# A change to a kernel

A Trainium2 kernel in raw Bass. Each change is traced through the code before it is run; then its result is given, and at the end why.

## The inputs

From the reference program:

~~~python
kernel_name = 'mk_seq_postln_d1_jaxref_r8_743b20'
~~~

The reference program's inputs, by name, type and shape:

~~~text
L0_attn_hidden_states: float32 [1, 1024, 512]
L0_attn_w_q: float32 [512, 4096]
L0_attn_w_k: float32 [512, 1024]
L0_attn_w_v: float32 [512, 1024]
L0_attn_w_o: float32 [4096, 512]
L0_attn_w_lq: float32 [512, 128]
L0_attn_w_lk: float32 [128, 4096]
L0_attn_w_lv: float32 [512, 4096]
L0_attn_w_lo: float32 [4096, 512]
L0_ffn_route_w: float32 [8, 512]
L0_ffn_A: float32 [8, 16, 512]
L0_ffn_Bw: float32 [8, 512, 16]
~~~

## The kernel

This version passes the check below. Parts that the changes do not touch are left out, as marked.

~~~python
from contextlib import ExitStack
import numpy as np
import concourse.bass as bass
from concourse import mybir
P = 128
F32 = mybir.dt.float32
F32R = mybir.dt.float32r
BF16 = mybir.dt.bfloat16
ALU = mybir.AluOpType
ACT = mybir.ActivationFunctionType
AX = mybir.AxisListType
S, D = 1024, 512
H, KVH, HD = 32, 8, 128
E, R = 8, 16
GROUPS = KVH
PAIRS = 2
CT = D // P
ST = S // P
HALF = HD // 2
EPS = 1e-5
MASKED = -1e30
STEPS = 4
TILES = STEPS * ST
CHUNKS = TILES // 2
LONG_BANKS = ((0, 1),)
SHORT_BANK = 2
T_BANKS = (3, 4, 5)
O_BANKS = (6, 7)
O_LAG_LONG = 3
PV_SHORT = 3
PV_SPLIT = True
PV_SHORT_BEFORE = False
ACT_ORDER = 'hoe'
DVE_ORDER = 'lmro'
HL = 0
LL = 1
OL = 0
R_LAG = 3
EARLY = 2
EARLY_E = 2
EARLY_R = 2
MID = 1
FIRST_STEP = 2
FIRST_AT = 5
T_LAG = 3
HEAD = {TILES - 2 + T_LAG: (0, 1), TILES + T_LAG: (2,)}
P_BUFS = 4
RAW_SLOTS = 3
SEED = 1
RAW_COLS = 1024
LOADS = ("q0", "kv", "lv0", "oa0", "ob0", "q1", "lv1", "oa1", "ob1")
POOL_LO = ("q0", "kv", "lv0", "q1", "lv1")
OUT_PARTS = (("ob", 0, 512, 1536), ("oa", 0, 1024, 0), ("ob", 512, 512, 1024))
OUT_AFTER = (CHUNKS - FIRST_AT, CHUNKS - 3, CHUNKS - 1)
STEP_WEIGHTS = ((2, 0), (2, 512), (2, 1536), (3, 1024))
UNITS = (
    [x for t in range(ST) for x in (("ql", t), ("kv", t))] + [("lv", x) for x in range(ST // 2)],
    [("ql", t) for t in range(ST)] + [("lv", x) for x in range(ST // 2)],
)
ROPES = tuple(sum(k != "lv" for k, _ in u) for u in UNITS)
LN_TILES = ST // 2
ORDER = (4, 3, 5, 2, 6, 1, 7, 0)
OUT_ORDER = tuple(2 * (ORDER[n] // 2) + x for n in (2, 3, 6, 7) for x in range(2))
BANKS = 4
def chunk_after(n):
    return n // 4 * 2 + n % 2, n // ST, ORDER[n % ST] // 2
PV_BEFORE, PV_AFTER, O_SLOT = {}, {}, {}
for _n in range(TILES):
    if _n % 4 == 2 and not PV_SPLIT:
        PV_AFTER.setdefault(_n + 1 + T_LAG, []).append((_n, 0, 2 * (ORDER[_n % ST] // 2) + 2))
        O_SLOT[_n + O_LAG_LONG + T_LAG] = _n
    elif _n % 4 == 2:
        _blocks = 2 * (ORDER[_n % ST] // 2) + 2
        PV_AFTER.setdefault(_n + 1 + T_LAG, []).append((_n, 0, _blocks // 2))
        PV_BEFORE.setdefault(_n + 2 + T_LAG, []).append((_n, _blocks // 2, _blocks))
        O_SLOT[_n + O_LAG_LONG + T_LAG] = _n
    if _n % 4 == 3:
        (PV_BEFORE if PV_SHORT_BEFORE else PV_AFTER).setdefault(_n + PV_SHORT + T_LAG, []).append((_n, 0, 2 * (ORDER[_n % ST] // 2) + 2))
        O_SLOT[_n + PV_SHORT + 1 + T_LAG] = _n
SLOTS = TILES + T_LAG + PV_SHORT + 2
def turned_at(pair, u):
    last = ROPES[pair] + 1
    if R_LAG == 3 and u == last:
        return (u - 3, u - 2)
    return (u - R_LAG,) if R_LAG <= u <= last else ()
def part_of_pt(n):
    i = ORDER[n % ST]
    return n % 2, 4 if i < 2 else 0, P * (i % 2)
def blocks_of(n):
    i = ORDER[n % ST]
    return [(0, min(i, 3) + 1)] + ([(4, i + 1)] if i > 3 else [])
UNITS_BEFORE = [sum(len(blocks_of(t)) for t in range(n)) for n in range(TILES + 1)]
T_UNITS = UNITS_BEFORE[-1]
SCORE_BANKS = [(SHORT_BANK,) if n % 2 else LONG_BANKS[n // 2 % len(LONG_BANKS)] for n in range(TILES)]
def last_user(n, bank):
    return max((t for t in range(n) if bank in SCORE_BANKS[t]), default=None)
def block_kernel(nc, xT, x, wlq, wq, wkv, wlk, wlv, wo, cos, sin, route_a, bwT, out):
    with ExitStack() as ctx:
        def sb(name, shape, dt=F32):
            return ctx.enter_context(nc.sbuf_tensor(name, shape, dt))
        def sem(name):
            return ctx.enter_context(nc.semaphore(name))
        ps = ctx.enter_context(nc.psum_tensor("ps", [P, 8, 512], F32))
# ... lines 104 to 106 left out
        v_hi, v_lo = sb("v_hi", [P, ST, HD], F32R), sb("v_lo", [P, ST, HD], F32R)
        ql_hi, ql_lo = sb("ql_hi", [P, 4, S], F32R), sb("ql_lo", [P, 4, S], F32R)
        lv_hi, lv_lo = sb("lv_hi", [P, 2, ST, HD], F32R), sb("lv_lo", [P, 2, ST, HD], F32R)
        o_hi, o_lo = sb("o_hi", [P, 2, S], F32R), sb("o_lo", [P, 2, S], F32R)
        pt_hi, pt_lo = sb("pt_hi", [P, 2, ST * 256], F32R), sb("pt_lo", [P, 2, ST * 256], F32R)
# ... lines 112 to 115 left out
        acc = sb("acc", [P, ST, D])
# ... lines 117 to 120 left out
        stats = sb("stats", [P, ST, 8])
# ... lines 122 to 126 left out
        def parts(name):
            half, at, n = {"q": (0, 0, 1024), "kv": (0, 1024, 1024), "lv": (1, 0, 1024)}[name.rstrip("01")]
            return pt_hi[:, half, at:at + n], pt_lo[:, half, at:at + n]
        q_w = [p.rearrange("p (c n) -> p c n", c=CT) for p in parts("q")]
        kv_w = [p.rearrange("p (c n) -> p c n", c=CT) for p in parts("kv")]
        lv_w = [p.rearrange("p (c n) -> p c n", c=CT) for p in parts("lv")]
        names = """x_in tab_in wlq_in res_in wlk_in ffn_in const_made x_hi_made x_lo_made wlq_hi_made wlq_lo_made
            lq_mm lq_hi_made lq_lo_made w_hi w_lo_pool wo_hi wo_lo wlk_hi_made wlk_lo_made
            ql_mm kv_mm lv_mm v_hi_made v_lo_made lv_hi_made lv_lo_made
            rope_mul rope_add rope_t rope_hi rope_lo
            scored maxed exped inverted normed turned pt_hi_made pt_lo_made pv_mm o_hi_made o_lo_made
            out_mm out_added ln_chain x1_made x1_turned x1T_made logits_mm route_chain wh_made wh_turned whT_made
            y_mm y_added ln2_chain ve_made root_made ve2_made root2_made finished stored""".split()
        q = {n: sem(n) for n in names}
        raw_in = [sem(f"raw_in{i}") for i in range(RAW_SLOTS)]
        def per_pair(g, pair, n, k):
            return g * (PAIRS * n) + (pair * n + k)
        def rope_base(g, pair, k):
            return g * sum(ROPES) + (pair * ROPES[0] + k)
        def load_landed(eng, g, name):
            i = LOADS.index(name)
            per_slot = len(LOADS) // RAW_SLOTS
            eng.wait_ge(raw_in[i % RAW_SLOTS], g * (16 * per_slot) + 16 * (i // RAW_SLOTS + 1))
        def output_weights(part, pair):
            name, at, n, to = OUT_PARTS[part]
            return (raw_of(f"{name}{pair}")[:, at:at + n], pt_hi[:, 1, to:to + n], pt_lo[:, 1, to:to + n])
        def raw_of(name):
            return raw[:, LOADS.index(name) % RAW_SLOTS, :]
        def scores_of(n):
            banks, w = SCORE_BANKS[n], P * (ORDER[n % ST] + 1)
            return ps[:, banks[0]:banks[-1] + 1:max(1, banks[-1] - banks[0]), 0:w // len(banks)]
        block = ctx.enter_context(nc.Block())
        @block.sync
        def _(sp):
            sp.dma_start(acc[:].rearrange("p t n -> p (t n)"), xT).then_inc(q["x_in"], 16)
            sp.dma_start(probs[:, 0, 0:512], wlq).then_inc(q["wlq_in"], 16)
            sp.dma_start(cos_sb[:], cos).then_inc(q["tab_in"], 16)
            sp.dma_start(sin_sb[:], sin).then_inc(q["tab_in"], 16)
            sp.wait_ge(q["x_lo_made"], CT)
            sp.dma_start(acc[:], x).then_inc(q["res_in"], 16)
            with sp.Fori(0, GROUPS) as g:
                for pair in range(PAIRS):
                    sp.wait_ge(q["wlk_lo_made"], SEED + per_pair(g, pair, 1, 0))
                    sp.dma_start(wlk_raw[:], wlk[g, pair]).then_inc(q["wlk_in"], 16)
                    for i, name in enumerate(LOADS):
                        if (i >= LOADS.index("q1")) != bool(pair):
                            continue
                        before = LOADS[i - RAW_SLOTS]
                        now = int(i >= RAW_SLOTS)
                        if before in POOL_LO:
                            n = POOL_LO.index(before) + 1
                            sp.wait_ge(q["w_lo_pool"], SEED + g * len(POOL_LO) + (n if now else 0))
                        else:
                            n = int(before[-1]) * 3 + (2 if before[:2] == "oa" else 3)
                            sp.wait_ge(q["wo_lo"], SEED + g * (PAIRS * 3) + (n if now else 0))
                        kind = name.rstrip("01")
                        src = {"q": lambda: wq[g, pair], "kv": lambda: wkv[g], "lv": lambda: wlv[g, pair],
                               "oa": lambda: wo[g, pair, 0], "ob": lambda: wo[g, pair, 1]}[kind]()
                        sp.dma_start(raw_of(name), src).then_inc(raw_in[i % RAW_SLOTS], 16)
            sp.wait_ge(q["wo_lo"], SEED + GROUPS * PAIRS * len(OUT_PARTS))
            sp.wait_ge(q["w_lo_pool"], SEED + GROUPS * len(POOL_LO))
            sp.dma_start(raw[:, 0, 0:CT * (E + E * R)], route_a).then_inc(q["ffn_in"], 16)
            sp.dma_start(raw[:, 1, 0:D], bwT).then_inc(q["ffn_in"], 16)
            for t in range(ST):
                sp.wait_ge(q["finished"], t + 1)
                sp.dma_start(out[:, t, :], acc[:, t, :]).then_inc(q["stored"], 16)
            sp.wait_ge(q["stored"], 16 * ST)
        @block.tensor
        def _(pe):
            def three(dst, hi_lo_a, hi_lo_b, first, last=False):
                (ah, al), (bh, bl) = hi_lo_a, hi_lo_b
                pe.matmul(dst, ah, bh, start=first, stop=False, skip_group_check=True)
                pe.matmul(dst, ah, bl, start=False, stop=False, skip_group_check=True)
                return pe.matmul(dst, al, bh, start=False, stop=last, skip_group_check=True)
            def x_tile(c, t):
                return [a[:, c, P * t:P * t + P] for a in (x_hi, x_lo)]
            def latent_query():
                pe.wait_ge(q["x_lo_made"], CT)
                pe.wait_ge(q["wlq_lo_made"], 1)
                for n in range(2):
                    for c in range(CT):
                        mm = three(ps[:, 4 + n, :],
                                   [a[:, 0, P * c:P * c + P] for a in (pt_hi, pt_lo)],
                                   [a[:, c, 512 * n:512 * n + 512] for a in (x_hi, x_lo)], c == 0, c == CT - 1)
                    mm.then_inc(q["lq_mm"], 1)
            def unit(g, pair, u, rows=(0, 1)):
                kind, t = UNITS[pair][u]
                bank = 4 + u % BANKS
                if u >= BANKS and rows[0] == 0:
                    k0, t0 = UNITS[pair][u - BANKS]
                    if k0 == "ql":
                        n = sum(k != "lv" for k, _ in UNITS[pair][:u - BANKS + 1])
                        pe.wait_ge(q["rope_mul"], rope_base(g, pair, n))
                    elif k0 == "kv":
                        pe.wait_ge(q["v_lo_made"], g * ST + (t0 + 1))
# ... lines 222 to 244 left out
            def turn_roped(g, pair, r):
                pe.wait_ge(q["rope_add"], rope_base(g, pair, r + 1))
                if r == 0:
                    pe.wait_ge(q["out_added"], SEED + per_pair(g, pair, ST, 0))
                else:
                    if r >= 2:
                        pe.wait_ge(q["rope_lo"], rope_base(g, pair, r - 1))
                n = 4 if UNITS[pair][r][0] == "ql" else 1
                for b in range(n):
                    mm = pe.transpose(ps[:, r % 2, P * b:P * b + P], probs[:, r % P_BUFS, P * b:P * b + P], ident[:])
                mm.then_inc(q["rope_t"], 1)
            def scores(g, pair, n):
                i = ORDER[n % ST]
                a, latent = divmod(n // ST, 2)
                if n == 0:
                    pe.wait_ge(q["rope_lo"], rope_base(g, pair, ROPES[pair]))
                keys = (ql_hi[:, 2 + a, :], ql_lo[:, 2 + a, :]) if latent else (k_hi[:], k_lo[:])
                lhs = [w[:, a, P * i:P * i + P] for w in (ql_hi, ql_lo)]
                w = P * (i + 1) // len(SCORE_BANKS[n])
                for x, bank in enumerate(SCORE_BANKS[n]):
                    last = last_user(n, bank)
                    if last is not None:
                        pe.wait_ge(q["exped"], per_pair(g, pair, TILES, last + 1))
                    mm = three(ps[:, bank, 0:w], lhs, [t[:, w * x:w * x + w] for t in keys], True)
                pe.matmul(ps[:, bank, w - P:w], ident_b[:], mask_b[:], start=False, stop=True,
                          skip_group_check=True).then_inc(q["scored"], 1)
            def turn_probs(g, pair, n):
                pe.wait_ge(q["normed"], per_pair(g, pair, TILES, n + 1))
                for x, (b0, b1) in enumerate(blocks_of(n)):
                    u = UNITS_BEFORE[n] + x
                    if u >= len(T_BANKS):
                        pe.wait_ge(q["pt_lo_made"], per_pair(g, pair, T_UNITS, u - len(T_BANKS) + 1))
                    elif T_BANKS[u] >= 4:
                        pe.wait_ge(q["lv_lo_made"], per_pair(g, pair, 4, T_BANKS[u] - 3))
                    for b in range(b0, b1):
                        mm = pe.transpose(ps[:, T_BANKS[u % len(T_BANKS)], P * (b - b0):P * (b - b0) + P],
                                          probs[:, n % P_BUFS, P * b:P * b + P], ident[:])
                    mm.then_inc(q["turned"], 1)
            def with_values(g, pair, n, j0, j1):
                m, step, c = chunk_after(n)
                a, latent = divmod(step, 2)
                last = 2 * c + 1
                half, first, _ = part_of_pt(n)
                if j0 == 0:
                    pe.wait_ge(q["pt_lo_made"], per_pair(g, pair, T_UNITS, UNITS_BEFORE[n + 1]))
                    if m == 0:
                        pe.wait_ge(q["lv_lo_made"], per_pair(g, pair, 4, 4))
                    if m >= len(O_BANKS):
                        pe.wait_ge(q["o_lo_made"], per_pair(g, pair, CHUNKS, m - len(O_BANKS) + 1))
                vals = [w[:, a] for w in (lv_hi, lv_lo)] if latent else [v_hi[:], v_lo[:]]
                for j in range(j0, j1):
                    q0 = P if j == last else 0
                    at = 256 * (first + j)
                    mm = three(ps[:, O_BANKS[m % len(O_BANKS)], 256 * (m % 2) + q0:256 * (m % 2) + 256], [w[:, j, :] for w in vals],
                               [w[:, half, at + q0:at + 256] for w in (pt_hi, pt_lo)], j == 0, j == last)
                if j1 == last + 1:
                    mm.then_inc(q["pv_mm"], 1)
            def outputs(g, pair, y, head=False):
                t = OUT_ORDER[y]
                early = y < sum(map(len, HEAD.values()))
                if head:
                    pe.wait_ge(q["exped"], per_pair(g, pair, TILES, TILES - (y < 2)))
                    pe.wait_ge(q["wo_lo"], SEED + per_pair(g, pair, len(OUT_PARTS), 1))
                    pe.wait_ge(q["o_lo_made"], per_pair(g, pair, CHUNKS, (FIRST_STEP + 1) * ST // 2))
                else:
                    pe.wait_ge(q["o_lo_made"], per_pair(g, pair, CHUNKS, 3 * ST // 2 + y // 2 + 1))
                if y >= 4:
                    pe.wait_ge(q["out_added"], SEED + per_pair(g, pair, ST, y - 3))
                for step in (FIRST_STEP,) if head else (0, 1, 3) if early else (2, 0, 1, 3):
                    a, latent = divmod(step, 2)
                    lhs = [w[:, a, P * t:P * t + P] for w in ((ql_hi, ql_lo) if latent else (o_hi, o_lo))]
                    made, at = STEP_WEIGHTS[step]
                    if y == 0 and not head:
                        pe.wait_ge(q["wo_lo"], SEED + per_pair(g, pair, len(OUT_PARTS), made))
                    mm = three(ps[:, y % 4, :], lhs, [w[:, 1, at:at + D] for w in (pt_hi, pt_lo)],
                               step == FIRST_STEP, step == STEPS - 1)
                if not head:
                    mm.then_inc(q["out_mm"], 1)
            pe.sem_inc(q["pv_mm"], SEED)
            pe.sem_inc(q["out_mm"], SEED)
            latent_query()
            pe.wait_ge(q["lq_lo_made"], 2)
            pe.wait_ge(q["const_made"], 6)
            with pe.Fori(0, GROUPS) as g:
                for pair in range(PAIRS):
# ... lines 330 to 339 left out
                        for r in turned_at(pair, u):
                            turn_roped(g, pair, r)
                    for k in range(SLOTS):
                        if EARLY + MID <= k < TILES:
                            scores(g, pair, k)
                        for y in HEAD.get(k, ()):
                            outputs(g, pair, y, head=True)
                        for n, j0, j1 in PV_BEFORE.get(k, ()):
                            with_values(g, pair, n, j0, j1)
                        if 0 <= k - T_LAG < TILES:
                            turn_probs(g, pair, k - T_LAG)
                        for n, j0, j1 in PV_AFTER.get(k, ()):
                            with_values(g, pair, n, j0, j1)
                    for y in range(ST):
                        outputs(g, pair, y)
            ra = raw[:, 0, 0:CT * (E + E * R)].rearrange("p (c n) -> p c n", c=CT)
            for t in range(ST + 2):
                if t < ST:
# ... lines 358 to 360 left out
                    for c in range(CT):
                        mm = pe.transpose(ps[:, t % 2, P * c:P * c + P], acc[:, t, P * c:P * c + P], ident[:])
                    mm.then_inc(q["x1_turned"], 1)
                if t >= 2:
                    if t == 2:
                        pe.wait_ge(q["ffn_in"], 32)
                        pe.wait_ge(q["out_added"], SEED + GROUPS * PAIRS * ST)
                    pe.wait_ge(q["x1T_made"], t - 1)
# ... lines 369 to 387 left out
        def _(act):
            def hi(dst, src):
                return nc.scalar.activation(dst, src, ACT.Copy)
            def weights_hi(g, name):
                load_landed(act, g, name)
                hi(parts(name)[0], raw_of(name)).then_inc(q["w_hi"], 1)
            def output_hi(g, pair, n):
                m, step, c = chunk_after(n)
                a, latent = divmod(step, 2)
                act.wait_ge(q["pv_mm"], SEED + per_pair(g, pair, CHUNKS, m + 1))
                hi((ql_hi if latent else o_hi)[:, a, 256 * c:256 * c + 256],
                   ps[:, O_BANKS[m % len(O_BANKS)], 256 * (m % 2):256 * (m % 2) + 256]).then_inc(q["o_hi_made"], 1)
                if m in OUT_AFTER:
                    part = OUT_AFTER.index(m)
                    if part < 2:
                        load_landed(act, g, f"{OUT_PARTS[part][0]}{pair}")
                    src, h, _ = output_weights(part, pair)
                    hi(h, src).then_inc(q["wo_hi"], 1)
            def probs_hi(g, pair, n):
                half, first, q0 = part_of_pt(n)
                dst = pt_hi[:, half, :].rearrange("p (j n) -> p j n", j=ST)
                for x, (b0, b1) in enumerate(blocks_of(n)):
                    u = UNITS_BEFORE[n] + x
                    act.wait_ge(q["turned"], per_pair(g, pair, T_UNITS, u + 1))
                    hi(dst[:, first + b0:first + b1, q0:q0 + P],
                       ps[:, T_BANKS[u % len(T_BANKS)], 0:P * (b1 - b0)].rearrange("p (j n) -> p j n", n=P)
                       ).then_inc(q["pt_hi_made"], 1)
            def exponentials(g, pair, n):
                act.wait_ge(q["maxed"], per_pair(g, pair, TILES, n + 1))
                if n >= P_BUFS:
                    act.wait_ge(q["turned"], per_pair(g, pair, T_UNITS, UNITS_BEFORE[n - P_BUFS + 1]))
                dst = probs[:, n % P_BUFS, 0:P * (ORDER[n % ST] + 1)]
                nc.scalar.activation(dst.rearrange("p (b n) -> p b n", b=len(SCORE_BANKS[n])), scores_of(n), ACT.Exp,
                                     bias=neg_max[:, n % 4:n % 4 + 1], scale=1.0,
                                     accum_out=row_sum[:, n % 4:n % 4 + 1]).then_inc(q["exped"], 1)
            xraw = acc[:].rearrange("p t n -> p (t n)").rearrange("p (c n) -> p c n", c=CT)
            act.wait_ge(q["wlq_in"], 16)
            hi(pt_hi[:, 0, 0:512], probs[:, 0, 0:512]).then_inc(q["wlq_hi_made"], 1)
            act.wait_ge(q["x_in"], 16)
            for c in range(CT):
                hi(x_hi[:, c, :], xraw[:, c, :]).then_inc(q["x_hi_made"], 1)
            for n in range(2):
                act.wait_ge(q["lq_mm"], n + 1)
                hi(lq_hi[:, 512 * n:512 * n + 512], ps[:, 4 + n, :]).then_inc(q["lq_hi_made"], 1)
            with act.Fori(0, GROUPS) as g:
                for pair in range(PAIRS):
                    act.wait_ge(q["pv_mm"], SEED + per_pair(g, pair, CHUNKS, 0))
                    act.wait_ge(q["wlk_in"], g * 32 + 16 * (pair + 1))
                    weights_hi(g, f"q{pair}")
                    hi(wlk_hi[:], wlk_raw[:]).then_inc(q["wlk_hi_made"], 1)
                    if pair == 0:
                        weights_hi(g, "kv")
                    act.wait_ge(q["out_mm"], SEED + per_pair(g, pair, ST, 0))
                    weights_hi(g, f"lv{pair}")
                    for u in range(len(UNITS[pair])):
                        if u == len(UNITS[pair]) - 1:
                            for n in range(EARLY_E):
                                exponentials(g, pair, n)
                        if u < len(UNITS[pair]):
                            kind, t = UNITS[pair][u]
                            bank = 4 + u % BANKS
                            if kind == "kv":
                                act.wait_ge(q["rope_mul"], rope_base(g, pair, u + 1))
                                hi(v_hi[:, t, :], ps[:, bank, P:2 * P]).then_inc(q["v_hi_made"], 1)
                            if kind == "lv":
                                act.wait_ge(q["lv_mm"], per_pair(g, pair, 4, t + 1))
                                hi(lv_hi[:, :, 2 * t:2 * t + 2, :].rearrange("p a t d -> p t a d"),
                                   ps[:, bank, :].rearrange("p (t a d) -> p t a d", t=2, a=2)).then_inc(q["lv_hi_made"], 1)
                        for r in turned_at(pair, u):
                            kind, t = UNITS[pair][r]
                            act.wait_ge(q["rope_t"], rope_base(g, pair, r + 1))
                            if kind == "ql":
                                hi(ql_hi[:, :, P * t:P * t + P],
                                   ps[:, r % 2, :].rearrange("p (a n) -> p a n", a=4)).then_inc(q["rope_hi"], 1)
                            else:
                                hi(k_hi[:, P * t:P * t + P], ps[:, r % 2, 0:P]).then_inc(q["rope_hi"], 1)
                    for k in range(SLOTS):
                        for op in ACT_ORDER:
                            if op == "o" and k in O_SLOT:
                                output_hi(g, pair, O_SLOT[k])
                            if op == "h" and 0 <= k - T_LAG - HL < TILES:
                                probs_hi(g, pair, k - T_LAG - HL)
                            if op == "e" and EARLY_E <= k < TILES:
                                exponentials(g, pair, k)
            def roots(signal, made):
                for half in range(2):
                    ts = slice(LN_TILES * half, LN_TILES * (half + 1))
                    act.wait_ge(q[signal], half + 1)
                    nc.scalar.activation(root[:, ts], ve[:, ts], ACT.Sqrt).then_inc(q[made], 1)
            roots("ve_made", "root_made")
            for t in range(ST):
                act.wait_ge(q["x1_turned"], t + 1)
                if t >= 6:
                    act.wait_ge(q["logits_mm"], t - 5)
                nc.scalar.activation(probs[:].rearrange("p b n -> p (b n)")[:, 512 * (t % 6):512 * (t % 6) + 512],
                                     ps[:, t % 2, :], ACT.Copy).then_inc(q["x1T_made"], 1)
            act.wait_ge(q["logits_mm"], ST)
            for t in range(ST):
                act.wait_ge(q["wh_turned"], t + 1)
                if t >= 2:
                    act.wait_ge(q["y_mm"], t - 1)
# ... lines 489 to 496 left out
            def link(ins):
                chain[0] += 1
                ins.then_inc(q["const_made"], 1)
                pool.wait_ge(q["const_made"], chain[0])
# ... lines 501 to 533 left out
        def _(dve):
            def lo(dst, src, h):
                return nc.vector.tensor_tensor(dst, src, h, ALU.subtract)
# ... lines 537 to 569 left out
            def values_lo(g, pair, u):
                kind, t = UNITS[pair][u]
                bank = 4 + u % BANKS
                if kind == "kv":
                    dve.wait_ge(q["v_hi_made"], g * ST + (t + 1))
                    lo(v_lo[:, t, :], ps[:, bank, P:2 * P], v_hi[:, t, :]).then_inc(q["v_lo_made"], 1)
                if kind == "lv":
                    dve.wait_ge(q["lv_hi_made"], per_pair(g, pair, 4, t + 1))
                    lo(lv_lo[:, :, 2 * t:2 * t + 2, :].rearrange("p a t d -> p t a d"),
                       ps[:, bank, :].rearrange("p (t a d) -> p t a d", t=2, a=2),
                       lv_hi[:, :, 2 * t:2 * t + 2, :].rearrange("p a t d -> p t a d")
                       ).then_inc(q["lv_lo_made"], 1)
            def rope_lo(g, pair, r):
                kind, t = UNITS[pair][r]
                dve.wait_ge(q["rope_hi"], rope_base(g, pair, r + 1))
                if kind == "ql":
                    lo(ql_lo[:, :, P * t:P * t + P], ps[:, r % 2, :].rearrange("p (a n) -> p a n", a=4),
                       ql_hi[:, :, P * t:P * t + P]).then_inc(q["rope_lo"], 1)
                else:
                    lo(k_lo[:, P * t:P * t + P], ps[:, r % 2, 0:P], k_hi[:, P * t:P * t + P]
                       ).then_inc(q["rope_lo"], 1)
            def probs_lo(g, pair, n):
                half, first, q0 = part_of_pt(n)
                h, l = (w[:, half, :].rearrange("p (j n) -> p j n", j=ST) for w in (pt_hi, pt_lo))
                for x, (b0, b1) in enumerate(blocks_of(n)):
                    u = UNITS_BEFORE[n] + x
                    dve.wait_ge(q["pt_hi_made"], per_pair(g, pair, T_UNITS, u + 1))
                    lo(l[:, first + b0:first + b1, q0:q0 + P],
                       ps[:, T_BANKS[u % len(T_BANKS)], 0:P * (b1 - b0)].rearrange("p (j n) -> p j n", n=P),
                       h[:, first + b0:first + b1, q0:q0 + P]).then_inc(q["pt_lo_made"], 1)
            def row_max(g, pair, n):
                dve.wait_ge(q["scored"], per_pair(g, pair, TILES, n + 1))
                nc.vector.tensor_reduce(neg_max[:, n % 4:n % 4 + 1], scores_of(n), AX.XY, ALU.max,
                                        negate=True).then_inc(q["maxed"], 1)
            def inverse(g, pair, n):
                dve.wait_ge(q["exped"], per_pair(g, pair, TILES, n + 1))
                nc.vector.reciprocal(inv_sum[:, n % 4:n % 4 + 1], row_sum[:, n % 4:n % 4 + 1]
                                     ).then_inc(q["inverted"], 1)
            def output_lo(g, pair, n):
                m, step, c = chunk_after(n)
                a, latent = divmod(step, 2)
                h, l = (w[:, a, 256 * c:256 * c + 256] for w in ((ql_hi, ql_lo) if latent else (o_hi, o_lo)))
                dve.wait_ge(q["o_hi_made"], per_pair(g, pair, CHUNKS, m + 1))
                lo(l, ps[:, O_BANKS[m % len(O_BANKS)], 256 * (m % 2):256 * (m % 2) + 256], h).then_inc(q["o_lo_made"], 1)
                if m in OUT_AFTER:
                    part = OUT_AFTER.index(m)
                    src, h, l = output_weights(part, pair)
                    dve.wait_ge(q["wo_hi"], per_pair(g, pair, len(OUT_PARTS), part + 1))
                    lo(l, src, h).then_inc(q["wo_lo"], 1)
            with dve.Fori(0, GROUPS) as g:
                for pair in range(PAIRS):
                    for u in range(len(UNITS[pair]) + 1):
                        if u == len(UNITS[pair]):
                            for n in range(EARLY + MID):
                                row_max(g, pair, n)
                            for n in range(EARLY_R):
                                inverse(g, pair, n)
                        if u >= 1:
                            values_lo(g, pair, u - 1)
                        if u < ROPES[pair]:
                            rope(g, pair, u)
                        for r in turned_at(pair, u):
                            rope_lo(g, pair, r)
                    for k in range(SLOTS):
                        for op in DVE_ORDER:
                            if op == "l" and 0 <= k - T_LAG - LL < TILES:
                                probs_lo(g, pair, k - T_LAG - LL)
                            if op == "m" and EARLY + MID <= k < TILES:
                                row_max(g, pair, k)
                            if op == "r" and EARLY_R <= k - 1 < TILES:
                                inverse(g, pair, k - 1)
                            if op == "o" and k - OL in O_SLOT:
                                output_lo(g, pair, O_SLOT[k - OL])
                    for y, t in enumerate(OUT_ORDER):
                        dve.wait_ge(q["out_mm"], SEED + per_pair(g, pair, ST, y + 1))
                        nc.vector.tensor_tensor(acc[:, t, :], ps[:, y % 4, :], acc[:, t, :], ALU.add
                                                ).then_inc(q["out_added"], 1)
            def link(name, count, ins):
                count[0] += 1
                ins.then_inc(q[name], 1)
                dve.wait_ge(q[name], count[0])
            def moments(name, count, t):
                link(name, count, nc.vector.bn_stats(stats[:, t, 0:6], acc[:, t, :]))
                link(name, count, nc.vector.bn_aggr(stats[:, t, 6:8], stats[:, t, 0:6]))
            def var_eps(half, signal):
                ts = slice(LN_TILES * half, LN_TILES * (half + 1))
                nc.vector.tensor_scalar(ve[:, ts], stats[:, ts, 7], EPS, None, ALU.add).then_inc(q[signal], 1)
            def inverse_root(name, count, half, signal):
                ts = slice(LN_TILES * half, LN_TILES * (half + 1))
                dve.wait_ge(q[signal], half + 1)
                link(name, count, nc.vector.reciprocal(rstd[:, ts], root[:, ts]))
                link(name, count, nc.vector.tensor_tensor(newton[:, ts], rstd[:, ts], rstd[:, ts], ALU.mult))
                link(name, count, nc.vector.tensor_tensor(newton[:, ts], newton[:, ts], ve[:, ts], ALU.mult))
                link(name, count, nc.vector.tensor_scalar(newton[:, ts], newton[:, ts], -0.5, 1.5, ALU.mult, ALU.add))
                link(name, count, nc.vector.tensor_tensor(rstd[:, ts], rstd[:, ts], newton[:, ts], ALU.mult))
            def finish(count, half):
                inverse_root("ln2_chain", count, half, "root2_made")
                for t in range(LN_TILES * half, LN_TILES * (half + 1)):
                    normalize(t).then_inc(q["finished"], 1)
            def normalize(t):
                return nc.vector.tensor_scalar(acc[:, t, :], acc[:, t, :], stats[:, t, 6:7], rstd[:, t:t + 1],
                                               ALU.subtract, ALU.mult)
            dve.wait_ge(q["out_added"], SEED + GROUPS * PAIRS * ST)
            ln = [0]
            for half in range(2):
                for t in range(LN_TILES * half, LN_TILES * (half + 1)):
                    moments("ln_chain", ln, t)
                var_eps(half, "ve_made")
            for half in range(2):
                inverse_root("ln_chain", ln, half, "root_made")
                for t in range(LN_TILES * half, LN_TILES * (half + 1)):
                    normalize(t).then_inc(q["x1_made"], 1)
            def step(ins):
                chain[0] += 1
                ins.then_inc(q["route_chain"], 1)
                dve.wait_ge(q["route_chain"], chain[0])
            chain = [0]
            dve.wait_ge(q["logits_mm"], ST)
            mix = ps[:, 4:8, :].rearrange("p b (y n) -> p (b y) n", y=2)
            logits, equal, ranked, first, weight = (route[:, i] for i in range(5))
# ... lines 690 to 696 left out
            for t in range(ST):
                nc.vector.tensor_tensor(raw[:, 2, P * t:P * t + P].rearrange("p (e r) -> p e r", e=E),
                                        mix[:, t, E:E + E * R].rearrange("p (e r) -> p e r", e=E),
                                        weight[:, t, :, None].to_broadcast([P, E, R]), ALU.mult).then_inc(q["wh_made"], 1)
            ln2 = [0]
            for half in range(2):
                for t in range(LN_TILES * half, LN_TILES * (half + 1)):
                    dve.wait_ge(q["y_mm"], t + 1)
                    nc.vector.tensor_tensor(acc[:, t, :], ps[:, 2 + t % 2, :], acc[:, t, :], ALU.add
                                            ).then_inc(q["y_added"], 1)
                    dve.wait_ge(q["y_added"], t + 1)
                    moments("ln2_chain", ln2, t)
                var_eps(half, "ve2_made")
                if half == 1:
                    finish(ln2, 0)
# ... lines 712 to 718 left out
def kernel(**inputs):
# ... lines 720 to 723 left out
    def by_pair(w):
        return w.reshape(CT, P, GROUPS, PAIRS, 256).transpose(2, 3, 1, 0, 4).reshape(GROUPS, PAIRS, P, CT * 256)
    cos, sin = rope_tables()
    kv = np.stack([a[n].reshape(CT, P, GROUPS, HD) for n in ("w_k", "w_v")], axis=3)
# ... lines 728 to 745 left out
    args = [nc.dram_tensor(k, v.shape, F32, kind="ExternalInput").ap() for k, v in arrays.items()]
    out = nc.dram_tensor("out", (S, D), F32, kind="ExternalOutput").ap()
# ... lines 748 to 751 left out
~~~

## The check

Each version is built for the chip and then run in the instruction-level simulator with its race detector on. The run must end, and the outputs must be finite and agree with the reference within bounds. A version can fail by a data race, a semaphore race, a deadlock, NaN or inf, wrong values, a read of memory that it has not written, or a refusal by the build. The simulator fills memory that was never written with NaN and refuses most reads of bytes that still belong to an earlier tile.

## Change 1, to the kernel above

~~~diff
--- before.py
+++ after.py
@@ -22,36 +22,23 @@
 STEPS = 4
 TILES = STEPS * ST
 CHUNKS = TILES // 2
-LONG_BANKS = ((0, 1),)
+LONG_BANKS = (0, 1)
 SHORT_BANK = 2
 T_BANKS = (3, 4, 5)
 O_BANKS = (6, 7)
-O_LAG_LONG = 3
-PV_SHORT = 3
-PV_SPLIT = True
-PV_SHORT_BEFORE = False
-ACT_ORDER = 'hoe'
-DVE_ORDER = 'lmro'
-HL = 0
-LL = 1
-OL = 0
 R_LAG = 3
-EARLY = 2
-EARLY_E = 2
-EARLY_R = 2
-MID = 1
-FIRST_STEP = 2
-FIRST_AT = 5
+EARLY, MID = 2, 1
 T_LAG = 3
-HEAD = {TILES - 2 + T_LAG: (0, 1), TILES + T_LAG: (2,)}
+LO_LAG = T_LAG + 1
+PV_LONG, PV_SHORT = 1, 3
 P_BUFS = 4
 RAW_SLOTS = 3
+RAW_COLS = 1024
 SEED = 1
-RAW_COLS = 1024
 LOADS = ("q0", "kv", "lv0", "oa0", "ob0", "q1", "lv1", "oa1", "ob1")
 POOL_LO = ("q0", "kv", "lv0", "q1", "lv1")
 OUT_PARTS = (("ob", 0, 512, 1536), ("oa", 0, 1024, 0), ("ob", 512, 512, 1024))
-OUT_AFTER = (CHUNKS - FIRST_AT, CHUNKS - 3, CHUNKS - 1)
+OUT_AFTER = (CHUNKS - 5, CHUNKS - 3, CHUNKS - 1)
 STEP_WEIGHTS = ((2, 0), (2, 512), (2, 1536), (3, 1024))
 UNITS = (
     [x for t in range(ST) for x in (("ql", t), ("kv", t))] + [("lv", x) for x in range(ST // 2)],
@@ -61,28 +48,29 @@
 LN_TILES = ST // 2
 ORDER = (4, 3, 5, 2, 6, 1, 7, 0)
 OUT_ORDER = tuple(2 * (ORDER[n] // 2) + x for n in (2, 3, 6, 7) for x in range(2))
+FIRST_STEP = 2
+HEAD = {TILES - 2 + T_LAG: (0, 1), TILES - 1 + T_LAG: (2,)}
+HEADS = sum(map(len, HEAD.values()))
 BANKS = 4
 def chunk_after(n):
     return n // 4 * 2 + n % 2, n // ST, ORDER[n % ST] // 2
-PV_BEFORE, PV_AFTER, O_SLOT = {}, {}, {}
-for _n in range(TILES):
-    if _n % 4 == 2 and not PV_SPLIT:
-        PV_AFTER.setdefault(_n + 1 + T_LAG, []).append((_n, 0, 2 * (ORDER[_n % ST] // 2) + 2))
-        O_SLOT[_n + O_LAG_LONG + T_LAG] = _n
-    elif _n % 4 == 2:
-        _blocks = 2 * (ORDER[_n % ST] // 2) + 2
-        PV_AFTER.setdefault(_n + 1 + T_LAG, []).append((_n, 0, _blocks // 2))
-        PV_BEFORE.setdefault(_n + 2 + T_LAG, []).append((_n, _blocks // 2, _blocks))
-        O_SLOT[_n + O_LAG_LONG + T_LAG] = _n
-    if _n % 4 == 3:
-        (PV_BEFORE if PV_SHORT_BEFORE else PV_AFTER).setdefault(_n + PV_SHORT + T_LAG, []).append((_n, 0, 2 * (ORDER[_n % ST] // 2) + 2))
-        O_SLOT[_n + PV_SHORT + 1 + T_LAG] = _n
-SLOTS = TILES + T_LAG + PV_SHORT + 2
+def blocks_of_product(n):
+    return 2 * (ORDER[n % ST] // 2) + 2
+PV, O_SLOT = {}, {}
+for _n in range(2, TILES, 4):
+    _blocks = blocks_of_product(_n)
+    _k = _n + T_LAG + PV_LONG
+    PV.setdefault(_k, []).append((_n, 0, _blocks // 2))
+    PV.setdefault(_k + 1, []).append((_n, _blocks // 2, _blocks))
+    O_SLOT[_k + 2] = _n
+for _n in range(3, TILES, 4):
+    _k = _n + T_LAG + PV_SHORT
+    PV.setdefault(_k, []).append((_n, 0, blocks_of_product(_n)))
+    O_SLOT[_k + 1] = _n
+SLOTS = max(O_SLOT) + 1
 def turned_at(pair, u):
-    last = ROPES[pair] + 1
-    if R_LAG == 3 and u == last:
-        return (u - 3, u - 2)
-    return (u - R_LAG,) if R_LAG <= u <= last else ()
+    last = ROPES[pair] + R_LAG - 2
+    return (u - R_LAG, u - R_LAG + 1) if u == last else (u - R_LAG,) if R_LAG <= u < last else ()
 def part_of_pt(n):
     i = ORDER[n % ST]
     return n % 2, 4 if i < 2 else 0, P * (i % 2)
@@ -91,9 +79,8 @@
     return [(0, min(i, 3) + 1)] + ([(4, i + 1)] if i > 3 else [])
 UNITS_BEFORE = [sum(len(blocks_of(t)) for t in range(n)) for n in range(TILES + 1)]
 T_UNITS = UNITS_BEFORE[-1]
-SCORE_BANKS = [(SHORT_BANK,) if n % 2 else LONG_BANKS[n // 2 % len(LONG_BANKS)] for n in range(TILES)]
-def last_user(n, bank):
-    return max((t for t in range(n) if bank in SCORE_BANKS[t]), default=None)
+def score_banks(n):
+    return (SHORT_BANK,) if n % 2 else LONG_BANKS
 def block_kernel(nc, xT, x, wlq, wq, wkv, wlk, wlv, wo, cos, sin, route_a, bwT, out):
     with ExitStack() as ctx:
         def sb(name, shape, dt=F32):
@@ -130,7 +117,7 @@
         q_w = [p.rearrange("p (c n) -> p c n", c=CT) for p in parts("q")]
         kv_w = [p.rearrange("p (c n) -> p c n", c=CT) for p in parts("kv")]
         lv_w = [p.rearrange("p (c n) -> p c n", c=CT) for p in parts("lv")]
-        names = """x_in tab_in wlq_in res_in wlk_in ffn_in const_made x_hi_made x_lo_made wlq_hi_made wlq_lo_made
+        names = """tab_in wlq_in res_in wlk_in ffn_in const_made x_hi_made x_lo_made wlq_hi_made wlq_lo_made
             lq_mm lq_hi_made lq_lo_made w_hi w_lo_pool wo_hi wo_lo wlk_hi_made wlk_lo_made
             ql_mm kv_mm lv_mm v_hi_made v_lo_made lv_hi_made lv_lo_made
             rope_mul rope_add rope_t rope_hi rope_lo
@@ -138,6 +125,7 @@
             out_mm out_added ln_chain x1_made x1_turned x1T_made logits_mm route_chain wh_made wh_turned whT_made
             y_mm y_added ln2_chain ve_made root_made ve2_made root2_made finished stored""".split()
         q = {n: sem(n) for n in names}
+        x_in = [sem(f"x_in{c}") for c in range(CT)]
         raw_in = [sem(f"raw_in{i}") for i in range(RAW_SLOTS)]
         def per_pair(g, pair, n, k):
             return g * (PAIRS * n) + (pair * n + k)
@@ -153,13 +141,15 @@
         def raw_of(name):
             return raw[:, LOADS.index(name) % RAW_SLOTS, :]
         def scores_of(n):
-            banks, w = SCORE_BANKS[n], P * (ORDER[n % ST] + 1)
-            return ps[:, banks[0]:banks[-1] + 1:max(1, banks[-1] - banks[0]), 0:w // len(banks)]
+            banks, w = score_banks(n), P * (ORDER[n % ST] + 1)
+            return ps[:, banks[0]:banks[-1] + 1, 0:w // len(banks)]
         block = ctx.enter_context(nc.Block())
         @block.sync
         def _(sp):
-            sp.dma_start(acc[:].rearrange("p t n -> p (t n)"), xT).then_inc(q["x_in"], 16)
             sp.dma_start(probs[:, 0, 0:512], wlq).then_inc(q["wlq_in"], 16)
+            for c in range(CT):
+                sp.dma_start(acc[:].rearrange("p t n -> p (t n)")[:, S * c:S * c + S], xT[:, S * c:S * c + S]
+                             ).then_inc(x_in[c], 16)
             sp.dma_start(cos_sb[:], cos).then_inc(q["tab_in"], 16)
             sp.dma_start(sin_sb[:], sin).then_inc(q["tab_in"], 16)
             sp.wait_ge(q["x_lo_made"], CT)
@@ -201,14 +191,15 @@
             def x_tile(c, t):
                 return [a[:, c, P * t:P * t + P] for a in (x_hi, x_lo)]
             def latent_query():
-                pe.wait_ge(q["x_lo_made"], CT)
                 pe.wait_ge(q["wlq_lo_made"], 1)
-                for n in range(2):
-                    for c in range(CT):
+                for c in range(CT):
+                    pe.wait_ge(q["x_lo_made"], c + 1)
+                    for n in range(2):
                         mm = three(ps[:, 4 + n, :],
                                    [a[:, 0, P * c:P * c + P] for a in (pt_hi, pt_lo)],
                                    [a[:, c, 512 * n:512 * n + 512] for a in (x_hi, x_lo)], c == 0, c == CT - 1)
-                    mm.then_inc(q["lq_mm"], 1)
+                        if c == CT - 1:
+                            mm.then_inc(q["lq_mm"], 1)
             def unit(g, pair, u, rows=(0, 1)):
                 kind, t = UNITS[pair][u]
                 bank = 4 + u % BANKS
@@ -260,11 +251,10 @@
                     pe.wait_ge(q["rope_lo"], rope_base(g, pair, ROPES[pair]))
                 keys = (ql_hi[:, 2 + a, :], ql_lo[:, 2 + a, :]) if latent else (k_hi[:], k_lo[:])
                 lhs = [w[:, a, P * i:P * i + P] for w in (ql_hi, ql_lo)]
-                w = P * (i + 1) // len(SCORE_BANKS[n])
-                for x, bank in enumerate(SCORE_BANKS[n]):
-                    last = last_user(n, bank)
-                    if last is not None:
-                        pe.wait_ge(q["exped"], per_pair(g, pair, TILES, last + 1))
+                w = P * (i + 1) // len(score_banks(n))
+                if n >= 2:
+                    pe.wait_ge(q["exped"], per_pair(g, pair, TILES, n - 1))
+                for x, bank in enumerate(score_banks(n)):
                     mm = three(ps[:, bank, 0:w], lhs, [t[:, w * x:w * x + w] for t in keys], True)
                 pe.matmul(ps[:, bank, w - P:w], ident_b[:], mask_b[:], start=False, stop=True,
                           skip_group_check=True).then_inc(q["scored"], 1)
@@ -301,7 +291,7 @@
                     mm.then_inc(q["pv_mm"], 1)
             def outputs(g, pair, y, head=False):
                 t = OUT_ORDER[y]
-                early = y < sum(map(len, HEAD.values()))
+                begun = y < HEADS
                 if head:
                     pe.wait_ge(q["exped"], per_pair(g, pair, TILES, TILES - (y < 2)))
                     pe.wait_ge(q["wo_lo"], SEED + per_pair(g, pair, len(OUT_PARTS), 1))
@@ -310,7 +300,7 @@
                     pe.wait_ge(q["o_lo_made"], per_pair(g, pair, CHUNKS, 3 * ST // 2 + y // 2 + 1))
                 if y >= 4:
                     pe.wait_ge(q["out_added"], SEED + per_pair(g, pair, ST, y - 3))
-                for step in (FIRST_STEP,) if head else (0, 1, 3) if early else (2, 0, 1, 3):
+                for step in (FIRST_STEP,) if head else (0, 1, 3) if begun else (2, 0, 1, 3):
                     a, latent = divmod(step, 2)
                     lhs = [w[:, a, P * t:P * t + P] for w in ((ql_hi, ql_lo) if latent else (o_hi, o_lo))]
                     made, at = STEP_WEIGHTS[step]
@@ -340,15 +330,13 @@
                         for r in turned_at(pair, u):
                             turn_roped(g, pair, r)
                     for k in range(SLOTS):
+                        for y in HEAD.get(k, ()):
+                            outputs(g, pair, y, head=True)
                         if EARLY + MID <= k < TILES:
                             scores(g, pair, k)
-                        for y in HEAD.get(k, ()):
-                            outputs(g, pair, y, head=True)
-                        for n, j0, j1 in PV_BEFORE.get(k, ()):
-                            with_values(g, pair, n, j0, j1)
                         if 0 <= k - T_LAG < TILES:
                             turn_probs(g, pair, k - T_LAG)
-                        for n, j0, j1 in PV_AFTER.get(k, ()):
+                        for n, j0, j1 in PV.get(k, ()):
                             with_values(g, pair, n, j0, j1)
                     for y in range(ST):
                         outputs(g, pair, y)
@@ -417,14 +405,14 @@
                 if n >= P_BUFS:
                     act.wait_ge(q["turned"], per_pair(g, pair, T_UNITS, UNITS_BEFORE[n - P_BUFS + 1]))
                 dst = probs[:, n % P_BUFS, 0:P * (ORDER[n % ST] + 1)]
-                nc.scalar.activation(dst.rearrange("p (b n) -> p b n", b=len(SCORE_BANKS[n])), scores_of(n), ACT.Exp,
+                nc.scalar.activation(dst.rearrange("p (b n) -> p b n", b=len(score_banks(n))), scores_of(n), ACT.Exp,
                                      bias=neg_max[:, n % 4:n % 4 + 1], scale=1.0,
                                      accum_out=row_sum[:, n % 4:n % 4 + 1]).then_inc(q["exped"], 1)
             xraw = acc[:].rearrange("p t n -> p (t n)").rearrange("p (c n) -> p c n", c=CT)
             act.wait_ge(q["wlq_in"], 16)
             hi(pt_hi[:, 0, 0:512], probs[:, 0, 0:512]).then_inc(q["wlq_hi_made"], 1)
-            act.wait_ge(q["x_in"], 16)
             for c in range(CT):
+                act.wait_ge(x_in[c], 16)
                 hi(x_hi[:, c, :], xraw[:, c, :]).then_inc(q["x_hi_made"], 1)
             for n in range(2):
                 act.wait_ge(q["lq_mm"], n + 1)
@@ -441,18 +429,17 @@
                     weights_hi(g, f"lv{pair}")
                     for u in range(len(UNITS[pair])):
                         if u == len(UNITS[pair]) - 1:
-                            for n in range(EARLY_E):
+                            for n in range(EARLY):
                                 exponentials(g, pair, n)
-                        if u < len(UNITS[pair]):
-                            kind, t = UNITS[pair][u]
-                            bank = 4 + u % BANKS
-                            if kind == "kv":
-                                act.wait_ge(q["rope_mul"], rope_base(g, pair, u + 1))
-                                hi(v_hi[:, t, :], ps[:, bank, P:2 * P]).then_inc(q["v_hi_made"], 1)
-                            if kind == "lv":
-                                act.wait_ge(q["lv_mm"], per_pair(g, pair, 4, t + 1))
-                                hi(lv_hi[:, :, 2 * t:2 * t + 2, :].rearrange("p a t d -> p t a d"),
-                                   ps[:, bank, :].rearrange("p (t a d) -> p t a d", t=2, a=2)).then_inc(q["lv_hi_made"], 1)
+                        kind, t = UNITS[pair][u]
+                        bank = 4 + u % BANKS
+                        if kind == "kv":
+                            act.wait_ge(q["rope_mul"], rope_base(g, pair, u + 1))
+                            hi(v_hi[:, t, :], ps[:, bank, P:2 * P]).then_inc(q["v_hi_made"], 1)
+                        if kind == "lv":
+                            act.wait_ge(q["lv_mm"], per_pair(g, pair, 4, t + 1))
+                            hi(lv_hi[:, :, 2 * t:2 * t + 2, :].rearrange("p a t d -> p t a d"),
+                               ps[:, bank, :].rearrange("p (t a d) -> p t a d", t=2, a=2)).then_inc(q["lv_hi_made"], 1)
                         for r in turned_at(pair, u):
                             kind, t = UNITS[pair][r]
                             act.wait_ge(q["rope_t"], rope_base(g, pair, r + 1))
@@ -462,13 +449,12 @@
                             else:
                                 hi(k_hi[:, P * t:P * t + P], ps[:, r % 2, 0:P]).then_inc(q["rope_hi"], 1)
                     for k in range(SLOTS):
-                        for op in ACT_ORDER:
-                            if op == "o" and k in O_SLOT:
-                                output_hi(g, pair, O_SLOT[k])
-                            if op == "h" and 0 <= k - T_LAG - HL < TILES:
-                                probs_hi(g, pair, k - T_LAG - HL)
-                            if op == "e" and EARLY_E <= k < TILES:
-                                exponentials(g, pair, k)
+                        if k in O_SLOT:
+                            output_hi(g, pair, O_SLOT[k])
+                        if 0 <= k - T_LAG < TILES:
+                            probs_hi(g, pair, k - T_LAG)
+                        if EARLY <= k < TILES:
+                            exponentials(g, pair, k)
             def roots(signal, made):
                 for half in range(2):
                     ts = slice(LN_TILES * half, LN_TILES * (half + 1))
@@ -620,10 +606,12 @@
                 for pair in range(PAIRS):
                     for u in range(len(UNITS[pair]) + 1):
                         if u == len(UNITS[pair]):
-                            for n in range(EARLY + MID):
+                            for n in range(EARLY):
                                 row_max(g, pair, n)
-                            for n in range(EARLY_R):
+                            for n in range(EARLY):
                                 inverse(g, pair, n)
+                            for n in range(EARLY, EARLY + MID):
+                                row_max(g, pair, n)
                         if u >= 1:
                             values_lo(g, pair, u - 1)
                         if u < ROPES[pair]:
@@ -631,15 +619,14 @@
                         for r in turned_at(pair, u):
                             rope_lo(g, pair, r)
                     for k in range(SLOTS):
-                        for op in DVE_ORDER:
-                            if op == "l" and 0 <= k - T_LAG - LL < TILES:
-                                probs_lo(g, pair, k - T_LAG - LL)
-                            if op == "m" and EARLY + MID <= k < TILES:
-                                row_max(g, pair, k)
-                            if op == "r" and EARLY_R <= k - 1 < TILES:
-                                inverse(g, pair, k - 1)
-                            if op == "o" and k - OL in O_SLOT:
-                                output_lo(g, pair, O_SLOT[k - OL])
+                        if 0 <= k - LO_LAG < TILES:
+                            probs_lo(g, pair, k - LO_LAG)
+                        if EARLY + MID <= k < TILES:
+                            row_max(g, pair, k)
+                        if EARLY <= k - 1 < TILES:
+                            inverse(g, pair, k - 1)
+                        if k in O_SLOT:
+                            output_lo(g, pair, O_SLOT[k])
                     for y, t in enumerate(OUT_ORDER):
                         dve.wait_ge(q["out_mm"], SEED + per_pair(g, pair, ST, y + 1))
                         nc.vector.tensor_tensor(acc[:, t, :], ps[:, y % 4, :], acc[:, t, :], ALU.add
@@ -648,9 +635,13 @@
                 count[0] += 1
                 ins.then_inc(q[name], 1)
                 dve.wait_ge(q[name], count[0])
-            def moments(name, count, t):
-                link(name, count, nc.vector.bn_stats(stats[:, t, 0:6], acc[:, t, :]))
-                link(name, count, nc.vector.bn_aggr(stats[:, t, 6:8], stats[:, t, 0:6]))
+            def moments(name, count, half):
+                for aggregate in (False, True):
+                    for t in range(LN_TILES * half, LN_TILES * (half + 1)):
+                        (nc.vector.bn_aggr(stats[:, t, 6:8], stats[:, t, 0:6]) if aggregate else
+                         nc.vector.bn_stats(stats[:, t, 0:6], acc[:, t, :])).then_inc(q[name], 1)
+                    count[0] += LN_TILES
+                    dve.wait_ge(q[name], count[0])
             def var_eps(half, signal):
                 ts = slice(LN_TILES * half, LN_TILES * (half + 1))
                 nc.vector.tensor_scalar(ve[:, ts], stats[:, ts, 7], EPS, None, ALU.add).then_inc(q[signal], 1)
@@ -672,8 +663,7 @@
             dve.wait_ge(q["out_added"], SEED + GROUPS * PAIRS * ST)
             ln = [0]
             for half in range(2):
-                for t in range(LN_TILES * half, LN_TILES * (half + 1)):
-                    moments("ln_chain", ln, t)
+                moments("ln_chain", ln, half)
                 var_eps(half, "ve_made")
             for half in range(2):
                 inverse_root("ln_chain", ln, half, "root_made")
@@ -704,8 +694,8 @@
                     dve.wait_ge(q["y_mm"], t + 1)
                     nc.vector.tensor_tensor(acc[:, t, :], ps[:, 2 + t % 2, :], acc[:, t, :], ALU.add
                                             ).then_inc(q["y_added"], 1)
-                    dve.wait_ge(q["y_added"], t + 1)
-                    moments("ln2_chain", ln2, t)
+                dve.wait_ge(q["y_added"], LN_TILES * (half + 1))
+                moments("ln2_chain", ln2, half)
                 var_eps(half, "ve2_made")
                 if half == 1:
                     finish(ln2, 0)
~~~

### Trace

1. Hunks in order.
 - Constants: `LONG_BANKS` becomes flat. The lag and order knobs are folded into `LO_LAG` = 4, `PV_LONG` = 1 and `PV_SHORT` = 3. `OUT_AFTER` keeps (11, 13, 15).
 - `HEAD`: y=2 moves from slot 35 to 34 (bank 2).
 - `PV_BEFORE` and `PV_AFTER` merge into `PV`; `O_SLOT`, `SLOTS` and `turned_at` are rewritten.
 - `score_banks` replaces `SCORE_BANKS` and `last_user`.
 - `x_in` splits into four semaphores with four DMAs into `acc`; the `wlq` load goes first.
 - `latent_query` loops c outside n (banks 4, 5).
 - `scores` gets one `exped` wait.
 - The PE slot loop becomes heads, scores, `turn_probs`, then all `PV` (`pt_hi`, `pt_lo`, banks 6, 7).
 - ACT slot order becomes o, h, e.
 - DVE: `row_max(2)` goes after the inverses; the slot body is l, m, r, o.
 - `moments` works per half (`ln_chain`, `ln2_chain`, `y_added`).

2. Input loads. `acc` flat is 8·512 = 4096 columns = 4·1024, so the four slices `S*c:S*c + S` tile it. Each has its own semaphore, and ACT waits `x_in[c]` ≥ 16 before reading slice c. Two of these four DMAs sharing one semaphore would make a wait at 16 ambiguous, but here none of the four share. The `x` reload of `acc` still sits behind `x_lo_made` ≥ 4. The code making `x_lo` is left out. No printed line still uses `q["x_in"]`.

3. `latent_query`. Do interleaved groups damage each other? n=0 uses bank 4 and n=1 bank 5. The Trainium skill's PSUM page limits the clearing by a starting matmul to its own bank, so the sums survive. `x_lo_made` ≥ c+1 precedes chunk c. The increments come at c=3, n=0 then n=1, matching `lq_mm` ≥ n+1 in ACT.

4. `scores`. Old: the last user of a bank is n-2, so the wait was `exped` ≥ (n-2)+1. New: `per_pair(..., n - 1)`, equal for n=2, 17, 31. The view `banks[0]:banks[-1] + 1` gives banks 0:2 or 2:3, as the old step of 1 did. `turned_at`: last = ROPES+1, with the same pairs returned.

5. Heads. y=0, 1 at slot 33 write banks 0, 1 after `exped` ≥ 31, which covers tile 30, their last user. y=2 at slot 34 waits `exped` ≥ 32, covering tile 31 in bank 2. Could the earlier place hang? Tile 31's exponential is ACT slot 31; its own `turned` wait goes through tile 27 (PE slot 30), and `probs_hi(28)` ahead of it in that slot needs tile 28 (PE slot 31). `o_lo_made` ≥ 12 needs m=11, i.e. n=23, whose product is at slot 29 and output at slot 30. All lie behind the PE's position, so no cycle arises.

6. PV table. n=2: `_k` = 2+3+1 = 6 holds blocks 0..2, slot 7 holds blocks 3..5, and `O_SLOT[8]` = 2. n=3: slot 9, `O_SLOT[10]`. n=6: slots 10 and 11, output 12. n=31: slot 37, output 38, so `SLOTS` = 39, and the last `probs_lo` needs only k=35. The old table has the same slots and outputs. What differs is the place in the slot: the second half of a long product was in `PV_BEFORE`, ahead of `turn_probs`; now it follows it.

7. Does that place matter? PE slot 7 runs `scores(7)`, `turn_probs(4)`, then `with_values(2, 3, 6)`. `part_of_pt(2)`: i=5, half 0, first 0. The product reads `w[:, half, at + q0:at + 256]` for j=3, 4, 5; for j=3, q0=0, so columns 768..1023 of half 0 of `pt_hi` and `pt_lo`.
 Tile 4 has i=6: half 0, first 0, q0 0, `blocks_of` = [(0,4), (4,7)]. `probs_hi(4)` writes `dst[:, first + b0:first + b1, q0:q0 + P]`, so its first unit covers j=0..3, columns 0..127 of each block. At j=3 that is columns 768..895. The second unit covers j=4..6. Both lie on bytes the product is to read: tile 0's probabilities, the left half of query chunk 2.

8. What holds ACT back? `probs_hi(4)` waits only `turned` ≥ `u + 1`, with u = UNITS_BEFORE[4] = 2+1+2+1 = 6, so 7. That increment is attached to the transposes of `turn_probs(4)`, which now precede the second-half matmuls. Since the Trainium skill's TensorE page has matmuls complete in program order, the increment formerly came after those reads; now it comes before and says nothing of them.

9. Could another ACT wait cover it? ACT's order is slot 6: `probs_hi(3)`, `exponentials(6)`; slot 7: `probs_hi(4)`, `exponentials(7)`; slot 8: `output_hi(2)`. The wait `pv_mm` ≥ SEED+1 for m=0 is in `output_hi(2)`, after the write. `exponentials(6)` waits `maxed` and `turned` for tile 2 only. The `pt_lo_made` waits in `turn_probs(4)` and the j0==0 branch hold PE, not ACT. Nothing closes it.

10. DVE has the same gap. `probs_lo(4)` at slot 8 comes before `output_lo(2)` and waits `pt_hi_made` ≥ 7, then writes `pt_lo` half 0 at j=0..3. Its chain leads back to `turned` ≥ 7, not to the product.

11. Middle trip: n=6, i=7, 8 blocks, second half j=4..7 at slot 11, after `turn_probs(8)`. Tile 8 has i=4, half 0, q0 0, blocks 0..4; its second unit writes j=4, which overlaps. The last, n=30, has its second half at slot 35, where `k - T_LAG` = 32 is outside the tiles, so that one is clean within its pair.

12. Short products. n=3 reads half 1, j 0..3 at slot 9; tiles 5 and 7 write half 1 from block 4, and tile 9 is turned at slot 12. n=7 reads blocks 4..5 at slot 13; tile 13 comes at slot 16. These remain ordered.

13. DVE prologue. `inverse(0)` and `inverse(1)` need `exped` ≥ 2, whose `row_max` calls precede them. `row_max(2)` then needs scores 2, which wait on `exped` ≥ 1. No cycle.

14. `moments`. Four `bn_stats`, count += 4, wait; four `bn_aggr`, count += 4, wait; `var_eps` then reads finished statistics. In the second pass `y_added` ≥ 4, then 8, precedes the statistics. The counts match the increments.

15. Weighing. The overlap of steps 7 to 10 is present in the first pair of the first group, at slot 7, on any schedule, because no semaphore links the second-half reads of `pt_hi` to ACT's write. Stale-order values might also come out wrong, but a race detector meets the unordered access first. The other hunks close. The forecast is a data race on `pt_hi` between the PE's product for tile 2 and `probs_hi(4)`.

Verdict before the run: it fails with a data race (chance of passing: 3 in 100).

### Result

The version failed with a data race.

~~~text
RaceCondition: Single-core race (core 0)
WRITE(pt_hi) without proper synchronization with prior op READ(pt_hi) which is PE instruction #457, but this WRITE is only synchronized with PE instructions through #451.
Prior Instruction I-811 :  PE Matmult out=[dt.float32@ps_set+3072:[[4096, 128], [1, 256]]] in=[dt.float32r@pt_hi_set+768:[[4096, 128], [1, 256]], dt.float32r@v_lo_set+384:[[1024, 128], [1, 128]]] start_tensor_calc=False stop_tensor_calc=False tile_size=(128, 128) tile_position=(0, 0) 
Current Instruction I-3381 : ACT Activation wait:S[turned]>=R[Activation_tmp_3378] out=[dt.float32r@pt_hi_set:[[4096, 128], [256, 4], [1, 128]]] in=[dt.float32@ps_set+1536:[[4096, 128], [1, 512]], 0, 1, 0] func=ActivationFunctionType.Copy  update:S[pt_hi_made]++1
~~~

## Trying a fix

Step 7, with 8 and 9, found it. `I-811` reads `pt_hi` at 768, `v_lo` at 384: tile 2's j=3. ACT's bank 3 write is `probs_hi(4)`'s first unit; its `turned` wait reaches PE #451, three transposes and three matmuls short of #457. Second halves must precede `turn_probs`.

~~~diff
--- before.py
+++ after.py
@@ -335,8 +335,12 @@
                         if EARLY + MID <= k < TILES:
                             scores(g, pair, k)
+                        for n, j0, j1 in PV.get(k, ()):
+                            if j0 > 0:
+                                with_values(g, pair, n, j0, j1)
                         if 0 <= k - T_LAG < TILES:
                             turn_probs(g, pair, k - T_LAG)
                         for n, j0, j1 in PV.get(k, ()):
-                            with_values(g, pair, n, j0, j1)
+                            if j0 == 0:
+                                with_values(g, pair, n, j0, j1)
                     for y in range(ST):
                         outputs(g, pair, y)
~~~

Each second half now comes before the transposes whose `turned` counts release ACT's writes of `pt_hi` and, through `pt_hi_made`, DVE's writes of `pt_lo`. First halves and short products stay after `turn_probs`, as in the passing kernel. Each table entry still runs once, so `pv_mm` counts hold, and no wait is added. The remaining risk is a fault hidden later in the run, in the earlier head for y=2 or the regrouped `moments`; their printed waits and counts close. Chance of passing: 94 in 100.

The patched version passed the check.

The run confirms that issuing the second halves ahead of `turn_probs` removes the race on `pt_hi`; the patched version was not run on a chip. The patch cures the fault and adds no wait. It gives up only the placing of all `PV` entries after `turn_probs`; the single `PV` table stays. The remaining hunks passed together, so none is proven alone.

## Why change 1 failed

Of PE's own matmuls and transposes, a count attached to one covers only that instruction and those before it in PE order. The code places the count, and the Trainium skill's TensorE page says that matmuls start and complete in program order. Before the change, `PV_BEFORE` issued these reads ahead of the transposes. A chip is exposed too, since engines synchronise only through semaphores; whether its values change was not run.

The trace in hindsight. The verdict before the run was right, and by the true cause. Steps 7 to 9 decided it, and they hold.

Step 10's second race, `probs_lo(4)` on `pt_lo`, follows from the code but was not run separately. The patched version lacks it, because the same reordering puts those reads ahead of the seventh `turned`. Step 11's case of tile 8 is removed likewise.

The pass also shows the split input loads, the single `exped` wait, the earlier head and the batched `moments` clean together in the simulator. Step 2 rested partly on the left-out code that makes `x_lo`, and step 13 partly on the left-out lines where the PE issues the first score tiles.

To carry over. When an edit moves a read past an instruction that increments a semaphore, check whether that semaphore was also what told another engine that the bytes read were free to overwrite.
